# A change to a kernel

A Trainium2 kernel in Tile. Each change is traced through the code before it is run; then its result is given, and at the end why.

## The inputs

The reference program's inputs, by name, type and shape:

~~~text
x: float32 [16, 256, 256]
ctx_1024: float32 [16, 120, 256]
L0_attn_W_KQV: float32 [768, 256]
L0_attn_W_O: float32 [256, 256]
L0_xattn_Wq: float32 [256, 256]
L0_xattn_bq: float32 [256]
L0_xattn_Wk: float32 [256, 256]
L0_xattn_bk: float32 [256]
L0_xattn_Wv: float32 [256, 256]
L0_xattn_bv: float32 [256]
L0_xattn_Wo: float32 [256, 256]
L0_xattn_bo: float32 [256]
L0_ffn_Wq: float32 [256, 512]
L0_ffn_bq: float32 [512]
L0_ffn_K1: float32 [64, 32]
L0_ffn_K2: float32 [64, 32]
L0_ffn_W_up: float32 [16384, 256]
L0_ffn_W_down: float32 [16384, 256]
L1_attn_ocr_context: float32 [4, 512, 256]
L1_attn_Wq: float32 [256, 256]
L1_attn_bq: float32 [256]
L1_attn_Wk: float32 [256, 256]
L1_attn_bk: float32 [256]
L1_attn_Wv: float32 [256, 256]
L1_attn_bv: float32 [256]
L1_attn_Wo: float32 [256, 256]
L1_attn_bo: float32 [256]
L1_attn_ocr_bias: float32 [256]
L1_xattn_w_cq: float32 [256]
L1_xattn_b_cq: float32 []
L1_xattn_w_c: float32 [256]
L1_xattn_b_c: float32 []
L1_xattn_w_q: float32 [256]
L1_xattn_b_q: float32 []
L1_xattn_W_l: float32 [256, 1024]
L1_xattn_b_l: float32 [256]
L1_ffn_W1: float32 [8, 256, 1024]
L1_ffn_b1: float32 [8, 1024]
L1_ffn_W2: float32 [8, 1024, 256]
L1_ffn_b2: float32 [8, 256]
L1_ffn_Wr: float32 [256, 8]
L1_ffn_br: float32 [8]
~~~

## The kernel

This version passes the check below. Parts that the changes do not touch are left out, as marked.

~~~python
import math
from contextlib import ExitStack
from collections import deque
from itertools import zip_longest
import concourse.bass as bass
import concourse.tile as tile
from concourse import mybir
from concourse._compat import with_exitstack
from concourse.masks import make_identity
F32 = mybir.dt.float32
U32 = mybir.dt.uint32
AF = mybir.ActivationFunctionType
ALU = mybir.AluOpType
AX = mybir.AxisListType
PSUM = bass.MemoryType.PSUM
P = 128
D = 256
S = 256
NH = 16
DH = 16
HG, HR = 4, 32
NQ = 120
EPS = 1e-5
NEG = -1.0e30
LOWEST = -3.0e38
PH, PK, PT = 8, 64, 10
PS = 13
HS = PH * PS
NHI, NLO = 128, 32
NE, FF = 8, 1024
R_W, R_FIRST, R_TOKEN, RW = 256, 258, 259, 260
WX = 2 * FF + FF // P + FF // P * D
C_XBQ, C_XBK, C_PBQ, C_ABQ, C_OCR, C_ABK, C_XBV, C_ABV, C_WCQ, C_WC, C_WQ = 0, 4, 8, 12, 16, 20, 24, 26, 28, 30, 32
N_COLV = C_WQ + 2
R_XBO, R_ABO, R_BL, R_BR, R_SC = 0, 256, 512, 768, 776
N_ROWV = R_SC + 3
@with_exitstack
def tile_decoder(ctx: ExitStack, tc: tile.TileContext, a: dict, out: bass.AP):
    nc = tc.nc
    B = a["x"].shape[0]
    NT = 2 * B
    CAP = B * S
    serial = [0]
    def T(pool, shape, tag, dt=F32, bufs=None):
        serial[0] += 1
        return pool.tile(shape, dt, tag=tag, name=f"{tag}_{serial[0]}", bufs=bufs)
    def pool(stack, name, bufs=1, space=None):
        kw = {} if space is None else {"space": space}
        return stack.enter_context(tc.tile_pool(name=name, bufs=bufs, **kw))
# ... lines 50 to 62 left out
    def col(c, n=1):
        return colv[:, c : c + n]
    def row(c, n):
        return rowv[:, c - R_BR : c - R_BR + n]
    def long_row(pool_, c):
        t = T(pool_, [1, D], "long_row")
        nc.scalar.dma_start(t, a["rowv"][:, c : c + D])
        return t
    xt = []
    def moments(wk, mean_var, x):
        st = T(wk, [P, 6], "bnst")
        nc.vector.bn_stats(st, x)
        nc.vector.bn_aggr(mean_var, st)
    def normalized(wk, b):
        xn = T(wk, [P, 2, D], "xn")
        for t in range(2):
            i = 2 * b + t
            nc.vector.tensor_scalar(
                xn[:, t, :], xt[b][:, t, :], mv[:, i, 0:1], rstd[:, i : i + 1], ALU.subtract, ALU.mult
            )
        return xn
    def fresh(wk, b, group=4):
        if b % group == 0:
            ts = range(2 * b, 2 * (b + group))
            for i in ts:
                moments(wk, mv[:, i, :], xt[i // 2][:, i % 2, :])
            std = T(wk, [P, 2 * group], "std")
            nc.scalar.activation(std, mv[:, ts.start : ts.stop, 1], AF.Sqrt, bias=eps)
            nc.vector.reciprocal(rstd[:, ts.start : ts.stop], std)
        return normalized(wk, b)
    def transposed(ps, xn, dst):
        pt = T(ps, [P, 2, 2, P], "t1")
        for dc in range(2):
            for t in range(2):
                nc.tensor.transpose(pt[:, dc, t, :], xn[:, t, dc * P : (dc + 1) * P], ident)
        nc.scalar.copy(dst, pt.rearrange("p c t n -> p c (t n)"))
    def project(o, w, c0, n, rhs, stop=True):
        for dc in range(2):
            nc.tensor.matmul(o, lhsT=w[:, dc, c0 : c0 + n], rhs=rhs[:, dc, :], start=dc == 0, stop=stop and dc == 1)
    def project_rows(o, xT, tok, w, c0, n, bias=None):
        nr = o.shape[0]
        if bias is not None:
            nc.tensor.matmul(o, lhsT=ones[:, 0:nr], rhs=bias, start=True, stop=False)
        for dc in range(2):
            nc.tensor.matmul(
                o, lhsT=xT[:, dc, tok], rhs=w[:, dc, c0 : c0 + n], start=bias is None and dc == 0, stop=dc == 1
            )
# ... lines 110 to 115 left out
                def others_go(k):
                    while k and others:
                        g = others.popleft()
                        if next(g, 0) is None:
                            others.append(g)
                            k -= 1
# ... lines 122 to 139 left out
    class Attention:
        def __init__(self, pools, prepare, ready, kts, causal=None, qbias=None, w=None, badd=None, then=None):
            self.wk, self.ps, self.psa, self.psb = pools
            self.prepare_, self.ready_, self.kts, self.causal, self.then = prepare, ready, kts, causal, then
            self.qbias, self.w, self.badd = qbias, w, badd
            self.c = {}
        def stages(self):
            return [self.prepare, self.ready, self.maxima, self.weigh, self.values, self.finish]
        def prepare(self, b):
            c = self.c[b] = {}
            yield from self.prepare_(b, c)
            nc.gpsimd.memset(c["q"][:, :, :, DH : DH + 1], 0.0)
            if self.badd is not None:
                nc.gpsimd.tensor_tensor(xt[b], xt[b], self.badd.unsqueeze(1).to_broadcast([P, 2, D]), ALU.add)
        def ready(self, b):
            c = self.c[b]
            yield from self.ready_(b, c)
            if "kT" not in c:
                c["kT"] = T(self.wk, [P, HG, S], "kT", bufs=3)
                yield from self.turned(c["kT"], c["k"])
            c["qT"] = T(self.wk, [P, HG, S], "qT", bufs=2)
            yield from self.turned(c["qT"], c["q"], self.qbias)
# ... lines 162 to 179 left out
        def scores(self, sc, lhs, ls, rhs, rs, g0, ng, rp):
            def one(r, g):
                rows_ = slice(HR * (rp + r), HR * (rp + r + 1))
                nc.tensor.matmul(
                    sc[0 : ls.stop - ls.start, r, g, 0 : rs.stop - rs.start],
                    lhsT=lhs[rows_, g0 + g, ls],
                    rhs=rhs[rows_, g0 + g, rs],
                    start=True,
                    stop=True,
                )
            return [lambda r=r, g=g: one(r, g) for g in range(ng) for r in range(2)]
# ... lines 191 to 241 left out
                            def after(sc=sc, pT=pT, kt=kt, kn=kn, ng=ng):
                                nc.scalar.activation(pT[0:kn], sc[0:kn], AF.Exp, scale=1.0 / math.sqrt(DH))
                                if self.causal is not None:
                                    own = pT[:, :, :, 0:P]
                                    nc.gpsimd.affine_select(
                                        own, own, pattern=[[0, 2], [0, ng], [1, P]], compare_op=ALU.is_ge, fill=0.0,
                                        base=0, channel_multiplier=-1,
                                    )
# ... lines 250 to 285 left out
        def finish(self, b):
# ... lines 287 to 303 left out
            del self.c[b]
    def ringed(pool_, shape, tag, n, value):
        ring = []
        for i in range(n):
            t = T(pool_, shape, f"{tag}{i}")
            nc.gpsimd.memset(t, value)
            ring.append(t)
        return ring
    def folded(st_pool, tmp, pb, w, bv, bo):
        bvb = T(tmp, [P, 2, P], "bvb")
        nc.vector.tensor_copy(bvb, col(bv, 2).unsqueeze(2).to_broadcast([P, 2, P]))
        for c in range(2):
            nc.tensor.matmul(pb, lhsT=bvb[:, c, :], rhs=w[:, c, :], start=c == 0, stop=False)
        nc.tensor.matmul(pb, lhsT=ones, rhs=long_row(tmp, bo), start=False, stop=True)
        r = T(st_pool, [P, D], "brow")
        nc.vector.tensor_copy(r, pb)
        return r
    def batch_of(dram, b):
        return dram[b * S : (b + 1) * S, :].rearrange("(t p) d -> p t d", p=P)
# ... lines 323 to 325 left out
    with ExitStack() as st:
# ... lines 327 to 351 left out
        def self_prepare(b, c):
# ... lines 353 to 356 left out
            for t in range(2):
                ts = slice(t * P, (t + 1) * P)
                pp = T(ps, [P, 2 * NH, 2, half], "t1")
                project_rows(pp.rearrange("p h s d -> p (h s d)"), xnT, ts, wa, 0, 2 * D)
                ra = T(wk, [P, 2 * NH, 2, half], "ra", bufs=1)
                rb = T(wk, [P, 2 * NH, 2, half], "rb", bufs=1)
# ... lines 363 to 385 left out
            for t in range(2):
                project_rows(pv[:, t, :], xnT, slice(t * P, (t + 1) * P), wa, 2 * D, D)
            nc.scalar.copy(v[:, :, :, 0:DH], pv.rearrange("p t (h d) -> p t h d", h=NH))
            yield
        def nothing(b, c):
            yield from ()
        def cross_prepare(b, c):
            cT = T(wk, [P, 2, NQ], "cT")
            nc.sync.dma_start(cT, a["ctxT"][b].rearrange("(c p) q -> p c q", p=P))
            xnT = T(wk, [P, 2, S], "xnT")
            transposed(ps, fresh(wk, b), xnT)
            yield
            q, v = c["q"], c["v"] = qs[(b + B) % 4], vs[(b + B) % 5]
            pq = T(ps, [P, 2, D], "t1")
            for t in range(2):
                project_rows(pq[:, t, :], xnT, slice(t * P, (t + 1) * P), wx, 0, D)
            nc.scalar.copy(q[:, :, :, 0:DH], pq.rearrange("p t (h d) -> p t h d", h=NH))
            c["cT"] = cT
# ... lines 404 to 417 left out
        def put_by(b):
            for t in range(2):
                moments(wk, mv[:, 2 * b + t, :], xt[b][:, t, :])
            nc.sync.dma_start(batch_of(xs, b), xt[b])
# ... lines 422 to 431 left out
        def both(i):
            return lambda v: layers[v // B].stages()[i](v % B)
        run([both(i) for i in range(6)], 2 * B, lambda v: 2 if v - 2 < B else 3)
    TS = 2 * P
    NTL = 2 * CAP // TS + NE - 1
    with ExitStack() as st:
        w6 = pool(st, "w6")
        s6 = st.enter_context(ExitStack())
        w3 = pool(s6, "w3")
        ps = pool(s6, "ps3", 1, PSUM)
        four = T(pool(s6, "four", 1, PSUM), [P, 4, 512], "four")
        state = {"turn": 0, "held": set(), "wanted": False, "heads": False}
        def part_of(i, shape):
            n = math.prod(shape[1:])
            names = "abc"[: len(shape) - 1]
            u = four[0 : shape[0], i, 0:n]
            if len(names) == 1:
                return u
            return u.rearrange(f"p ({' '.join(names)}) -> p {' '.join(names)}", **dict(zip(names, shape[1:])))
        def bank(shape, hold=False):
            held = state["held"]
            while len(held) == 4 or hold and state["wanted"]:
                yield
            i = next(k % 4 for k in range(state["turn"], state["turn"] + 4) if k % 4 not in held)
            state["turn"] = i + 1
            if hold:
                held.add(i)
                return part_of(i, shape), i
            return part_of(i, shape)
        def drop(i):
            state["held"].discard(i)
        def all_banks():
            state["wanted"] = True
            while state["held"]:
                yield
            state["wanted"] = False
        wq = T(w3, [P, 2, PH * PK], "wq")
        nc.sync.dma_start(wq, a["p_wq"].rearrange("(c p) e -> p c e", p=P))
        keys12 = T(w3, [P, 2 * P], "keys12")
        nc.sync.dma_start(keys12, a["p_keys"])
        wa = T(w3, [P, 2, 5 * D], "wa")
        nc.scalar.dma_start(wa, a["l1a_w"].rearrange("(c p) e -> p c e", p=P))
        wl = T(w3, [P, 8, D], "wl")
# ... lines 475 to 478 left out
        nc.scalar.dma_start(b2, a["m_b2"])
        def iota_(pool_, shape, tag, step, base=0, by_row=0):
            t = T(pool_, [P, shape], tag)
            nc.gpsimd.iota(
                t, pattern=[[step, shape]], base=base, channel_multiplier=by_row, allow_small_or_imprecise_dtypes=True
            )
            return t
# ... lines 486 to 490 left out
        tiles = iota_(w6, NTL, "tiles", 1)
# ... lines 492 to 498 left out
        with ExitStack() as su:
            tmp = pool(su, "tmp")
            along = iota_(tmp, P, "along", 1)
            nc.vector.tensor_scalar(before_me, along, part, None, ALU.is_gt)
            pb = part_of(0, [P, D])
            nc.tensor.matmul(pb, lhsT=ones, rhs=long_row(tmp, R_BL), start=True, stop=True)
            nc.vector.tensor_copy(badd, pb)
            wao = wa[:, :, 4 * D : 5 * D]
            brow = folded(w3, tmp, part_of(1, [P, D]), wao, C_ABV, R_ABO)
        NBD = P + 2
        band_at = (0, P - 2)
# ... lines 510 to 519 left out
        NC = 16
        L = 4
        STEPS = NLO // L
        NA, NB = 2 * PT, (PT - 2) * 3
        X = {}
        sc = T(wk, [P, 2 * PH, PK], "sc")
        def fetch(b):
            X[b] = T(wk, [P, 2, D], "x", bufs=7)
            nc.sync.dma_start(X[b], batch_of(xs, b))
        def front(u, res):
# ... lines 530 to 535 left out
            for dc in range(2):
                nc.tensor.transpose(pt[:, dc, :], xn[:, dc * P : (dc + 1) * P], ident)
            xnT = res["xnT"] = T(wk, [P, 2, P], "xnT", bufs=5)
            nc.scalar.copy(xnT, pt)
            yield
            pq = T(ps, [P, 4, P], "hid")
            for c in range(4):
                project(pq[:, c, :], wq, c * P, P, xnT)
            qT = T(wk, [P, 4, P], "qT")
            for c in range(4):
# ... lines 546 to 574 left out
        def choice(res):
# ... lines 576 to 580 left out
            def halves(u):
                return (
                    u[:, :, 0:NA].rearrange("p h (i j) -> p h i j", j=PT),
                    u[:, :, NA : NA + NB].rearrange("p h (i j) -> p h i j", j=3),
                )
# ... lines 586 to 621 left out
            X = T(wk, [P, 3, PH, NA + NB], "X")
            nc.vector.tensor_tensor(X[:, 0], on, ex, ALU.mult)
            for k in range(2):
                for o, m, (i0, i1, nj) in zip(halves(X[:, 1 + k]), halves(on), parts):
                    w = ix4[:, :, 0, i0:i1].unsqueeze(3) if k == 0 else ix4[:, :, 1, 0:nj].unsqueeze(2)
                    nc.vector.tensor_tensor(o, m, w.to_broadcast([P, PH, i1 - i0, nj]), ALU.mult)
            yield
# ... lines 629 to 631 left out
            def at(i, j):
                return i * PT + j if i < 2 else NA + (i - 2) * 3 + j
            def cells(i, j, n=1):
                return Xf[:, :, at(i, j) : at(i, j) + n]
# ... lines 636 to 653 left out
        def turned(slots):
            wij = T(ps, [HS, 3, P], "wij")
            for i in range(3):
                nc.tensor.transpose(wij[:, i, :], slots[:, i].rearrange("p h s -> p (h s)"), ident)
            w = T(wk, [HS, P], "w", bufs=2)
            nc.scalar.copy(w, wij[:, 0, :])
            return wij, w
        def places(turned, c):
            wij, w = turned
            cs = slice(c * NC, (c + 1) * NC)
            hot = []
            for k in (1, 2):
                t = T(wk, [HS, NC, PK], f"hot{k}", bufs=2)
                nc.vector.tensor_tensor(
                    t,
                    wij[:, k, cs].unsqueeze(2).to_broadcast([HS, NC, PK]),
                    iota[0:HS].unsqueeze(1).to_broadcast([HS, NC, PK]),
                    ALU.is_equal,
                )
                hot.append(t)
            nc.gpsimd.tensor_tensor(
                hot[1], hot[1], w[:, cs].unsqueeze(2).to_broadcast([HS, NC, PK]), ALU.mult
            )
            return hot
        def spread(gate, hot, c):
            hi, hj = hot
            pg = T(ps, [NHI, NC, NLO], "t")
            for t in range(NC):
                for q in range(4):
                    i0, j0 = (q // 2) * NLO, (q % 2) * NLO
                    nc.tensor.matmul(
                        pg[q * NLO : (q + 1) * NLO, t, :],
                        lhsT=hi[:, t, i0 : i0 + NLO],
                        rhs=hj[:, t, j0 : j0 + NLO],
                        start=True,
                        stop=True,
                    )
            nc.scalar.copy(gate[:, :, c * NC : (c + 1) * NC].rearrange("p l t -> p t l"), pg)
        LAG = 2
        AHEAD = 2
        down, up = deque(), deque()
        def load(n):
            for parts, name, shape, i in ((down, "dn", [P, 2, L, NHI], n), (up, "up", [NHI, L, D], n - LAG)):
                if 0 <= i < NT * STEPS:
                    t = T(wk, shape, name, bufs=AHEAD + 1)
                    nc.sync.dma_start(t, a[f"p_{name}"][i % STEPS])
                    parts.append(t)
        def hidden(u, s, held):
            unit = units[u]
            if s < STEPS:
                load(u * STEPS + s + AHEAD)
                dn = down.popleft().rearrange("p c l e -> p c (l e)")
                ph = T(ps, [NHI, L, P], "hid")
                for i in range(L):
                    project(ph[:, i, :], dn, i * NHI, NHI, unit["xnT"])
                hg = T(wk, [NHI, L, P], "hg", bufs=LAG + 1)
                nc.scalar.activation(hg, ph, AF.Gelu)
                nc.gpsimd.tensor_tensor(hg, hg, unit["gate"][:, s * L : (s + 1) * L, :], ALU.mult)
                held.append(hg)
        def summed(u, s, acc, held):
            if s >= LAG:
                hg = held.pop(0)
                w_up = up.popleft()
                for i in range(L):
                    l = (s - LAG) * L + i
                    nc.tensor.matmul(acc, lhsT=hg[:, i, :], rhs=w_up[:, i, :], start=l == 0, stop=l == NLO - 1)
        def normalization(x, name):
            mvb = T(wk, [P, 2, 2], f"mv_{name}")
            for t in range(2):
                moments(wk, mvb[:, t, :], x[:, t, :])
            r = T(wk, [P, 2], f"rstd_{name}")
            nc.scalar.activation(r, mvb[:, :, 1], AF.Sqrt, bias=eps)
            return mvb, r
        def normal(x, mvb, r, name):
            nc.vector.reciprocal(r, r)
            xn = T(wk, [P, 2, D], f"{name}", bufs=3 if name == "a" else 5)
            for t in range(2):
                nc.vector.tensor_scalar(
                    xn[:, t, :], x[:, t, :], mvb[:, t, 0:1], r[:, t : t + 1], ALU.subtract, ALU.mult
                )
            return xn
        def features_first(xn, tag, bufs):
            pt = yield from bank([P, 2, 2, P])
            for dc in range(2):
                for t in range(2):
                    nc.tensor.transpose(pt[:, dc, t, :], xn[:, t, dc * P : (dc + 1) * P], ident)
            xnT = T(wk, [P, 2, S], tag, bufs=bufs)
            nc.scalar.copy(xnT, pt.rearrange("p c t n -> p c (t n)"))
            return xnT
        def band_group(g, xnT, ao):
            hs = slice(HG * g, HG * (g + 1))
            def queries(pt):
                for t in range(2):
                    nc.tensor.transpose(
                        pt[:, t * P : (t + 1) * P], q_all[:, t, hs, :].rearrange("p h r -> p (h r)"), ident
                    )
            def score(lhs, rhs):
                for j in range(2):
                    for r in range(HG):
                        rr = slice(HR * r, HR * (r + 1))
                        nc.tensor.matmul(
                            four[:, r, j * S : (j + 1) * S], lhsT=lhs[rr, j * P : (j + 1) * P], rhs=rhs[rr, :],
                            start=True, stop=True,
                        )
            pk = yield from bank([P, 2, S])
            project(pk[:, 0, :], wa, D + g * P, P, xnT)
            queries(pk[:, 1, :])
            kT = T(wk, [P, S], "kT", bufs=2)
            nc.scalar.activation(kT, pk[:, 0, :], AF.Identity, bias=col(C_ABK + g))
            qT = T(wk, [P, S], "qgT")
            nc.scalar.activation(qT, pk[:, 1, :], AF.Identity, bias=qb[:, g : g + 1])
            yield
            yield
            yield from all_banks()
            score(qT, kT)
            state["held"].update(range(4))
            yield
            nc.vector.tensor_reduce(
                q_all[:, :, hs, DH].rearrange("p t r -> p r t"), four.rearrange("p r (t k) -> p r t k", t=2),
                AX.X, ALU.max,
            )
            state["held"].clear()
            yield
            pt = yield from bank([P, S])
            queries(pt)
            qmT = T(wk, [P, S], "qmT")
            nc.scalar.activation(qmT, pt, AF.Identity, bias=qb[:, g : g + 1])
            yield
            yield
            yield from all_banks()
            score(kT, qmT)
            pT = T(wk, [P, HG, 2, S], "pT")
            for kt in range(2):
                nc.scalar.activation(
                    pT[:, :, kt, :], four[:, :, kt * S : (kt + 1) * S], AF.Exp, scale=1.0 / math.sqrt(DH)
                )
                own = pT[:, :, kt, band_at[kt] : band_at[kt] + NBD]
                nc.gpsimd.tensor_tensor(
                    own, own, bandf[:, kt, :].unsqueeze(1).to_broadcast([P, HG, NBD]), ALU.mult
                )
            yield
            yield
            yield
            oT = yield from bank([P, S])
            for kt in range(2):
                for r in range(HG):
                    nc.tensor.matmul(
                        oT[HR * r : HR * (r + 1), :], lhsT=v_all[:, kt, HG * g + r, :], rhs=pT[:, r, kt, :],
                        start=kt == 0, stop=kt == 1,
                    )
            oS = T(wk, [P, S], "oS")
            nc.scalar.copy(oS, oT)
            yield
            yield
            o, i_o = yield from bank([P, 2, HG, HR], True)
            for t in range(2):
                nc.tensor.transpose(
                    o[:, t].rearrange("p h r -> p (h r)"), oS[:, t * P : (t + 1) * P], ident
                )
            yield
            rs = T(wk, [P, 2, HG], "rs")
            nc.vector.reciprocal(rs, o[:, :, :, DH])
            for t in range(2):
                nc.vector.tensor_tensor(
                    ao[:, t, hs, :], o[:, t, :, 0:DH], rs[:, t].unsqueeze(2).to_broadcast([P, HG, DH]), ALU.mult
                )
            drop(i_o)
        BETWEEN = 9
        def band(b):
            x = X[b]
            cx = T(wk, [NQ, D], "cx", bufs=2)
            nc.sync.dma_start(cx, a["ctx"][b])
            cT = T(wk, [P, 2, NQ], "cT", bufs=2)
            nc.sync.dma_start(cT, a["ctxT"][b].rearrange("(c p) q -> p c q", p=P))
            mvb, r = normalization(x, "a")
            yield
            xn = normal(x, mvb, r, "a")
            nc.gpsimd.tensor_tensor(x, x, brow.unsqueeze(1).to_broadcast([P, 2, D]), ALU.add)
            yield
            xnT = yield from features_first(xn, "a", 3)
            yield
            yield
            while state["heads"]:
                yield
            state["heads"] = True
            for i, to in ((0, q_all), (3, v_all)):
                pq = yield from bank([P, 2, D])
                for t in range(2):
                    project_rows(pq[:, t, :], xnT, slice(t * P, (t + 1) * P), wa, i * D, D)
                nc.scalar.copy(to[:, :, :, 0:DH], pq.rearrange("p t (h d) -> p t h d", h=NH))
                if i == 0:
                    nc.gpsimd.memset(q_all[:, :, :, DH : DH + 1], 0.0)
                yield
            yield
            ao = T(wk, [P, 2, D], "a", bufs=3).rearrange("p t (h d) -> p t h d", d=DH)
            groups, n = [], 0
            while groups or n <= BETWEEN * (HG - 1):
                if n % BETWEEN == 0 and n < BETWEEN * HG:
                    groups.append(band_group(n // BETWEEN, xnT, ao))
                groups = [g for g in groups if next(g, 0) is None]
                n += 1
                yield
            state["heads"] = False
            pt = yield from bank([P, 2, 2, P])
            for t in range(2):
                aof = ao[:, t].rearrange("p h d -> p (h d)")
                for k in range(2):
                    nc.tensor.transpose(pt[:, k, t, :], aof[:, k * P : (k + 1) * P], ident)
            aoT = T(wk, [P, 2, S], "a", bufs=3)
            nc.scalar.copy(aoT, pt.rearrange("p k t n -> p k (t n)"))
            yield
            yield
            y, i_y = yield from bank([P, 2, D], True)
            for t in range(2):
                project_rows(y[:, t], aoT, slice(t * P, (t + 1) * P), wao, 0, D)
            yield
            nc.vector.tensor_add(x, x, y)
            drop(i_y)
            going.append(flow(b, x, cx, cT))
        def flow(b, x, cx, cT):
            qc = T(wk, [P, 2, NQ], "qc")
            for dc in range(2):
                nc.gpsimd.tensor_scalar(
                    qc[:, dc, :], cT[:, dc, :], col(C_WCQ + dc), col(C_WC + dc), ALU.mult, ALU.add
                )
            mvb, r = normalization(x, "f")
            yield
            xn = normal(x, mvb, r, "f")
            nc.gpsimd.tensor_tensor(x, x, badd.unsqueeze(1).to_broadcast([P, 2, D]), ALU.add)
            pr, i_pr = yield from bank([1, NQ], True)
            for dc in range(2):
                nc.tensor.matmul(pr, lhsT=col(C_WQ + dc), rhs=cT[:, dc, :], start=dc == 0, stop=dc == 1)
            yield
            qrow = T(wk, [1, NQ], "qrow")
            nc.vector.tensor_scalar(qrow, pr, bsum, None, ALU.add)
            drop(i_pr)
            xnT = yield from features_first(xn, "f", 5)
            yield
            yield
            nm = T(wk, [P, 2], "nm")
            e = T(wk, [P, 2, NQ], "e")
            z = T(wk, [P, 2], "z")
            p_s, i_p_s = yield from bank([P, 2, NQ], True)
            for t in range(2):
                project_rows(p_s[:, t], xnT, slice(t * P, (t + 1) * P), qc, 0, NQ, qrow)
            yield
            nc.vector.tensor_reduce(nm, p_s, AX.X, ALU.max, negate=True)
            for t in range(2):
                nc.scalar.activation(
                    e[:, t], p_s[:, t], AF.Exp, bias=nm[:, t : t + 1], accum_out=z[:, t : t + 1]
                )
            drop(i_p_s)
            yield
            pm, i_pm = yield from bank([1, 2, P], True)
            for t in range(2):
                nc.tensor.matmul(pm[:, t, :], lhsT=nm[:, t : t + 1], rhs=ident, start=True, stop=True)
            yield
            nc.vector.reciprocal(z, z)
            for t in range(2):
                nc.scalar.activation(e[:, t], e[:, t], AF.Copy, scale=z[:, t : t + 1])
            low = T(wk, [1, 1], "low")
            nc.vector.tensor_reduce(low, pm, AX.XY, ALU.min)
            be = T(wk, [1, 2, P], "be")
            bz = T(wk, [1, 1], "bz")
            nc.scalar.activation(be, pm, AF.Exp, bias=low, scale=-1.0, accum_out=bz)
            drop(i_pm)
            yield
            nc.vector.reciprocal(bz, bz)
            pt = yield from bank([NQ, 2, P])
            for t in range(2):
                nc.tensor.transpose(pt[:, t, :], e[:, t], ident)
            aT = T(wk, [NQ, 2, P], "aT")
            nc.scalar.copy(aT, pt)
            yield
            pb = yield from bank([P, 2])
            for t in range(2):
                nc.tensor.matmul(pb[:, t : t + 1], lhsT=be[:, t, :], rhs=bz, start=True, stop=True)
            batt = T(wk, [P, 2], "batt")
            nc.scalar.copy(batt, pb)
            yield
            pc, i_pc = yield from bank([P, 2, S], True)
            for dc in range(2):
                nc.tensor.matmul(
                    pc[:, dc, :], lhsT=cx[:, dc * P : (dc + 1) * P], rhs=aT.rearrange("p t n -> p (t n)"),
                    start=True, stop=True,
                )
            att = T(wk, [P, 2, S], "f", bufs=5)
# ... lines 941 to 944 left out
                    nc.tensor.matmul(
                        pd[:, dc : dc + 1], lhsT=xn[:, t, dc * P : (dc + 1) * P], rhs=batt[:, t : t + 1],
                        start=t == 0, stop=t == 1,
                    )
            q2c = T(wk, [P, 2], "q2c")
            nc.scalar.copy(q2c, pd)
            yield
            both = T(wk, [P, 2, S], "f", bufs=5)
            nc.vector.tensor_tensor(both, xnT, pc, ALU.mult)
            drop(i_pc)
            wb = T(wk, [P, 2, D], "f", bufs=5)
            for dc in range(2):
                nc.vector.scalar_tensor_tensor(
                    wb[:, dc, :], wl[:, 6 + dc, :], q2c[:, dc : dc + 1], wl[:, dc, :], ALU.mult, ALU.add
                )
            yield
            y, i_y = yield from bank([P, 2, D], True)
            parts = [(u, w, c) for u, w in ((att, wl[:, 2:4]), (both, wl[:, 4:6]), (xnT, wb)) for c in range(2)]
            for t in range(2):
                for i, (u, w, c) in enumerate(parts):
                    nc.tensor.matmul(
                        y[:, t], lhsT=u[:, c, t * P : (t + 1) * P], rhs=w[:, c, :], start=i == 0, stop=i == 5
                    )
                yield
            nc.vector.tensor_add(x, x, y)
            drop(i_y)
            mvb, r = normalization(x, "r")
            yield
            nc.vector.reciprocal(r, r)
            shift = T(wk, [P, 2], "shift")
            nc.vector.scalar_tensor_tensor(shift, mvb[:, :, 0], -1.0, r, ALU.mult, ALU.mult)
            xr = T(wk, [P, 2, RW], "xr")
            for t in range(2):
                nc.scalar.activation(
                    xr[:, t, 0:D], x[:, t, :], AF.Identity, bias=shift[:, t : t + 1], scale=r[:, t : t + 1]
                )
            yield
            yield
            xT = yield from features_first(xr[:, :, 0:D], "f", 5)
            yield
            yield
            pl, i_pl = yield from bank([P, 2, NE], True)
            for t in range(2):
                project_rows(pl[:, t], xT, slice(t * P, (t + 1) * P), wr, 0, NE, row(R_BR, NE))
            yield
            def over(u):
                return u.unsqueeze(2).to_broadcast([P, 2, NE])
            red = T(wk, [P, 2], "red")
            rw = T(wk, [P, 2, NE], "rw")
            nc.vector.tensor_reduce(red, pl, AX.X, ALU.max)
            nc.vector.tensor_tensor(rw, pl, over(red), ALU.subtract)
            drop(i_pl)
            nc.scalar.activation(rw, rw, AF.Exp)
            yield
            nc.vector.tensor_reduce(red, rw, AX.X, ALU.add)
            nc.vector.reciprocal(red, red)
            nc.vector.tensor_tensor(rw, rw, over(red), ALU.mult)
            top = T(wk, [P, 2, 8], "top")
            topi = T(wk, [P, 2, 8], "topi", U32)
            for t in range(2):
                nc.vector.max(out=top[:, t, :], in_=rw[:, t, :])
            for t in range(2):
                nc.vector.max_index(out=topi[:, t, :], in_max=top[:, t, :], in_values=rw[:, t, :])
# ... lines 1008 to 1010 left out
            for k in range(2):
                nc.vector.tensor_tensor(
                    pick[:, k], over(first[:, k]), iota8.unsqueeze(1).to_broadcast([P, 2, NE]), ALU.is_equal
                )
            either = T(wk, [P, 2, NE], "either")
            nc.vector.tensor_add(either, pick[:, 0], pick[:, 1])
            yield
            nc.vector.tensor_tensor(rw, rw, either, ALU.mult)
            nc.vector.tensor_reduce(red, rw, AX.X, ALU.add)
            nc.vector.reciprocal(red, red)
            nc.vector.tensor_tensor(rw, rw, over(red), ALU.mult)
            pr, i_pr = yield from bank([P, 2, 2, NE], True)
            for i, w in enumerate((before_me, all_ones)):
                nc.tensor.matmul(pr[:, i], lhsT=w, rhs=either, start=True, stop=True)
            yield
            pt = yield from bank([NE, 2, P])
            for t in range(2):
                nc.tensor.transpose(pt[:, t, :], rw[:, t, :], ident)
            rT = T(wk, [NE, 2, P], "rT")
            nc.scalar.copy(rT, pt)
            now = free.pop()
            then = T(w6, [P, 2, NE], f"free{(b + 1) % 2}")
            free.append(then)
            nc.vector.tensor_add(now[:, 1], now[:, 0], pr[:, 1, 0])
            nc.vector.tensor_add(then[:, 0], now[:, 1], pr[:, 1, 1])
# ... lines 1036 to 1039 left out
            for i, u in enumerate((place, rw)):
                for k in range(2):
                    nc.vector.tensor_tensor(got[:, i, k], pick[:, k], u, ALU.mult)
            slot = T(wk, [P, 2, 2], "slot")
            nc.vector.tensor_reduce(slot, got[:, 0], AX.X, ALU.add)
            nc.vector.tensor_reduce(
                xr[:, :, R_W : R_W + 2].rearrange("p t k -> p k t"), got[:, 1], AX.X, ALU.add
            )
            sloti = T(wk, [P, 2, 2], "sloti", U32)
            nc.vector.tensor_copy(sloti, slot)
            nc.vector.tensor_copy(xr[:, :, R_FIRST], first[:, 0])
            nc.gpsimd.iota(
                xr[:, :, R_TOKEN], pattern=[[P, 2]], base=b * S, channel_multiplier=1,
                allow_small_or_imprecise_dtypes=True,
            )
            for t in range(2):
# ... lines 1056 to 1058 left out
                        out_offset=bass.IndirectOffsetOnAxis(ap=sloti[:, k, t : t + 1], axis=0),
                        in_=xr[:, t, :],
                        in_offset=None,
                    )
                    tc.declare_no_dep(ins.ins, group="rows", reason="no two tokens have one place")
                    tc.add_to_no_dep_group("rows", ins.ins)
            yield
            yield
            y, i_y = yield from bank([P, 2, D], True)
            for t in range(2):
                nc.tensor.matmul(y[:, t], lhsT=rT[:, t, :], rhs=b2, start=True, stop=True)
            yield
            nc.vector.tensor_add(x, x, y)
            drop(i_y)
# ... lines 1073 to 1078 left out
        std = T(wk, [P, NT], "std")
        nc.scalar.activation(std, mv[:, :, 1], AF.Sqrt, bias=eps)
        nc.vector.reciprocal(rstd, std)
        nc.vector.scalar_tensor_tensor(shift, mv[:, :, 0], -1.0, rstd, ALU.mult, ALU.mult)
        units, going = {}, []
        def later():
            for g in list(going):
                if next(g, 0) is not None:
                    going.remove(g)
        def add(u, acc):
            b, t = divmod(u, 2)
            nc.vector.tensor_add(X[b][:, t, :], X[b][:, t, :], acc)
            if t == 1:
                going.append(band(b))
        acc, fronting = None, iter(())
        with tc.manual_schedule(engines={mybir.EngineType.PE, mybir.EngineType.DVE}):
            for v in range(-1, NT + 3):
                if v == -1:
                    fetch(0)
                if v % 2 and v + 3 < NT:
                    fetch((v + 3) // 2)
                for k in (v + 1, v):
                    if 0 <= k < NT:
                        units.setdefault(k, {})
                listing = lists(units[v]) if 0 <= v < NT else iter(())
                choosing = choice(units[v - 1]) if 0 <= v - 1 < NT else iter(())
                before, fronting = fronting, front(v + 1, units[v + 1]) if v + 1 < NT else iter(())
                spreading, summing = units.get(v - 2), units.get(v - 3)
                if spreading is not None:
                    spreading["gate"] = T(wk, [NHI, NLO, P], "gate", bufs=2)
                held = []
                if v == 2:
                    for n in range(AHEAD):
                        load(n)
                for s in range(STEPS):
                    if s == 0 and v >= 4:
                        add(v - 4, acc)
                    if s == 0 and spreading is not None:
                        hot = places(spreading["turned"], 0)
                    if s == LAG and summing is not None:
                        acc = T(ps, [P, D], "acc")
                    if summing is not None:
                        hidden(v - 3, s, held)
                    later()
                    now = hot if spreading is not None else None
                    if s < STEPS - 1 and spreading is not None:
                        hot = places(spreading["turned"], s + 1)
                    if summing is not None:
                        summed(v - 3, s, acc, held)
                    later()
                    next(choosing, None)
                    if s in (0, 2, 3, 5):
                        next(before if s == 0 else fronting, None)
                    if spreading is not None:
                        spread(spreading["gate"], now, s)
                    if s == STEPS - 1 and 0 <= v - 1 < NT:
                        units[v - 1]["turned"] = turned(units[v - 1]["slots"])
                    later()
                    next(listing, None)
                if summing is not None:
                    for s in range(STEPS, STEPS + LAG):
                        if v == NT + 2:
                            load((v - 3) * STEPS + s + AHEAD)
                        summed(v - 3, s, acc, held)
                    del units[v - 3]
            add(NT - 1, acc)
            while going:
                later()
        count = T(w6, [P, NE], "count")
        nc.vector.tensor_sub(count, free[0][:, 0], regions)
        s6.close()
        ws = pool(st, "ws", 2)
        wk = pool(st, "wk6", 2)
# ... lines 1152 to 1166 left out
        def by_tile(u):
            return u.unsqueeze(1).to_broadcast([P, NTL, NE])
        def of_tile(u, n=NE):
            return u.unsqueeze(2).to_broadcast([P, NTL, n])
# ... lines 1171 to 1173 left out
        nc.vector.tensor_reduce(et, past, AX.X, ALU.add)
        nc.vector.tensor_scalar(et, et, float(NE - 1), None, ALU.min)
        eti = T(w6, [P, NTL], "eti", U32)
        nc.vector.tensor_copy(eti, et)
# ... lines 1178 to 1192 left out
        nc.vector.tensor_scalar(ct, ct, -1.0, None, ALU.add)
        nc.vector.tensor_tensor(rank, rank, of_tile(ct, 2), ALU.min)
        nc.vector.tensor_scalar(rank, rank, 0.0, None, ALU.max)
        nc.vector.scalar_tensor_tensor(rank, of_tile(et, 2), float(CAP), rank, ALU.mult, ALU.add)
        source = T(w6, [P, NTL, 2], "source", U32)
# ... lines 1198 to 1265 left out
    def cols(u):
        return np.asarray(u).reshape(-1, P).T
    def rows(*us):
        return np.concatenate([np.asarray(u).reshape(1, -1) for u in us], axis=1)
# ... lines 1270 to 1273 left out
    def by_rows(u, behind=0.0):
        u = np.asarray(u)
        r = np.zeros((*u.shape[:-1], NH, HR), f)
        r[..., 0:DH] = u.reshape(*u.shape[:-1], NH, DH)
        r[..., DH] = behind
        return r.reshape(*u.shape[:-1], NH * HR)
    def qkvo(layer):
        w = [np.asarray(v[f"{layer}_W{n}"]).T for n in "qkvo"]
        return np.concatenate([w[0], by_rows(w[1]), w[2], w[3]], axis=1)
# ... lines 1283 to 1350 left out
def kernel(**inputs):
# ... lines 1352 to 1356 left out
    aps = {
        n: nc.dram_tensor(f"in_{n}", u.shape, mybir.dt.from_np(u.dtype), kind="ExternalInput").ap()
        for n, u in arrays.items()
    }
    shape = arrays["x"].shape
    n = shape[0] * shape[1]
    out = nc.dram_tensor("out_y", (n + P, D), F32, kind="ExternalOutput").ap()
# ... lines 1364 to 1368 left out
~~~

## The check

Each version is built for the chip and then run in the instruction-level simulator with its race detector on. The run must end, and the outputs must be finite and agree with the reference within bounds. A version can fail by a data race, a semaphore race, a deadlock, NaN or inf, wrong values, a read of memory that it has not written, or a refusal by the build. The simulator fills memory that was never written with NaN and refuses most reads of bytes that still belong to an earlier tile. Tile gives a tile its slot at its first write; tiles of one tag take their slots in the order in which the code first writes them, while other ready work may be reordered; a deadlock over slots is found when the kernel is built.

## Change 1, to the kernel above

~~~diff
--- before.py
+++ after.py
@@ -440,7 +440,9 @@
         w3 = pool(s6, "w3")
         ps = pool(s6, "ps3", 1, PSUM)
         four = T(pool(s6, "four", 1, PSUM), [P, 4, 512], "four")
-        state = {"turn": 0, "held": set(), "wanted": False, "heads": False}
+        state = {"slot": 0, "turn": 0, "wanted": False, "heads": False, "more": True}
+        HELD = 1 << 30
+        free_at = [0] * 4
         def part_of(i, shape):
             n = math.prod(shape[1:])
             names = "abc"[: len(shape) - 1]
@@ -449,22 +451,23 @@
                 return u
             return u.rearrange(f"p ({' '.join(names)}) -> p {' '.join(names)}", **dict(zip(names, shape[1:])))
         def bank(shape, hold=False):
-            held = state["held"]
-            while len(held) == 4 or hold and state["wanted"]:
-                yield
-            i = next(k % 4 for k in range(state["turn"], state["turn"] + 4) if k % 4 not in held)
+            while state["wanted"] or min(free_at) > state["slot"]:
+                yield
+            i = next(k % 4 for k in range(state["turn"], state["turn"] + 4) if free_at[k % 4] <= state["slot"])
             state["turn"] = i + 1
-            if hold:
-                held.add(i)
-                return part_of(i, shape), i
-            return part_of(i, shape)
+            free_at[i] = HELD if hold else state["slot"] + READ
+            return (part_of(i, shape), i) if hold else part_of(i, shape)
         def drop(i):
-            state["held"].discard(i)
+            free_at[i] = state["slot"] + READ
         def all_banks():
-            state["wanted"] = True
-            while state["held"]:
+            while max(free_at) > state["slot"]:
+                state["wanted"] = True
                 yield
             state["wanted"] = False
+        def pause(n):
+            for _ in range(n):
+                yield
+        READ, READ_ALL, COPIED, TAKEN, WEIGHED = 2, 4, 3, 2, 5
         wq = T(w3, [P, 2, PH * PK], "wq")
         nc.sync.dma_start(wq, a["p_wq"].rearrange("(c p) e -> p c e", p=P))
         keys12 = T(w3, [P, 2 * P], "keys12")
@@ -705,6 +708,8 @@
                 dn = down.popleft().rearrange("p c l e -> p c (l e)")
                 ph = T(ps, [NHI, L, P], "hid")
                 for i in range(L):
+                    if i == L // 2:
+                        yield
                     project(ph[:, i, :], dn, i * NHI, NHI, unit["xnT"])
                 hg = T(wk, [NHI, L, P], "hg", bufs=LAG + 1)
                 nc.scalar.activation(hg, ph, AF.Gelu)
@@ -762,26 +767,25 @@
             nc.scalar.activation(kT, pk[:, 0, :], AF.Identity, bias=col(C_ABK + g))
             qT = T(wk, [P, S], "qgT")
             nc.scalar.activation(qT, pk[:, 1, :], AF.Identity, bias=qb[:, g : g + 1])
-            yield
-            yield
+            yield from pause(COPIED)
             yield from all_banks()
             score(qT, kT)
-            state["held"].update(range(4))
+            free_at[:] = [HELD] * 4
             yield
             nc.vector.tensor_reduce(
                 q_all[:, :, hs, DH].rearrange("p t r -> p r t"), four.rearrange("p r (t k) -> p r t k", t=2),
                 AX.X, ALU.max,
             )
-            state["held"].clear()
-            yield
+            free_at[:] = [state["slot"] + READ] * 4
+            yield from pause(TAKEN)
             pt = yield from bank([P, S])
             queries(pt)
             qmT = T(wk, [P, S], "qmT")
             nc.scalar.activation(qmT, pt, AF.Identity, bias=qb[:, g : g + 1])
-            yield
-            yield
+            yield from pause(COPIED)
             yield from all_banks()
             score(kT, qmT)
+            free_at[:] = [state["slot"] + READ_ALL] * 4
             pT = T(wk, [P, HG, 2, S], "pT")
             for kt in range(2):
                 nc.scalar.activation(
@@ -791,9 +795,7 @@
                 nc.gpsimd.tensor_tensor(
                     own, own, bandf[:, kt, :].unsqueeze(1).to_broadcast([P, HG, NBD]), ALU.mult
                 )
-            yield
-            yield
-            yield
+            yield from pause(WEIGHED)
             oT = yield from bank([P, S])
             for kt in range(2):
                 for r in range(HG):
@@ -801,10 +803,10 @@
                         oT[HR * r : HR * (r + 1), :], lhsT=v_all[:, kt, HG * g + r, :], rhs=pT[:, r, kt, :],
                         start=kt == 0, stop=kt == 1,
                     )
+            state["heads"] = g < HG - 1
             oS = T(wk, [P, S], "oS")
             nc.scalar.copy(oS, oT)
-            yield
-            yield
+            yield from pause(COPIED)
             o, i_o = yield from bank([P, 2, HG, HR], True)
             for t in range(2):
                 nc.tensor.transpose(
@@ -818,7 +820,7 @@
                     ao[:, t, hs, :], o[:, t, :, 0:DH], rs[:, t].unsqueeze(2).to_broadcast([P, HG, DH]), ALU.mult
                 )
             drop(i_o)
-        BETWEEN = 9
+        BETWEEN = 12
         def band(b):
             x = X[b]
             cx = T(wk, [NQ, D], "cx", bufs=2)
@@ -826,13 +828,12 @@
             cT = T(wk, [P, 2, NQ], "cT", bufs=2)
             nc.sync.dma_start(cT, a["ctxT"][b].rearrange("(c p) q -> p c q", p=P))
             mvb, r = normalization(x, "a")
-            yield
+            yield from pause(TAKEN)
             xn = normal(x, mvb, r, "a")
             nc.gpsimd.tensor_tensor(x, x, brow.unsqueeze(1).to_broadcast([P, 2, D]), ALU.add)
-            yield
+            yield from pause(TAKEN)
             xnT = yield from features_first(xn, "a", 3)
-            yield
-            yield
+            yield from pause(COPIED)
             while state["heads"]:
                 yield
             state["heads"] = True
@@ -845,15 +846,18 @@
                     nc.gpsimd.memset(q_all[:, :, :, DH : DH + 1], 0.0)
                 yield
             yield
+            yield
             ao = T(wk, [P, 2, D], "a", bufs=3).rearrange("p t (h d) -> p t h d", d=DH)
-            groups, n = [], 0
-            while groups or n <= BETWEEN * (HG - 1):
-                if n % BETWEEN == 0 and n < BETWEEN * HG:
-                    groups.append(band_group(n // BETWEEN, xnT, ao))
+            groups, n, wait = [], 0, 0
+            while groups or n < HG:
+                if wait <= 0 and n < HG:
+                    groups.append(band_group(n, xnT, ao))
+                    n += 1
+                    wait = BETWEEN if state["more"] else 2 * BETWEEN // 3
                 groups = [g for g in groups if next(g, 0) is None]
-                n += 1
-                yield
-            state["heads"] = False
+                wait -= 1
+                yield
+            yield
             pt = yield from bank([P, 2, 2, P])
             for t in range(2):
                 aof = ao[:, t].rearrange("p h d -> p (h d)")
@@ -861,8 +865,7 @@
                     nc.tensor.transpose(pt[:, k, t, :], aof[:, k * P : (k + 1) * P], ident)
             aoT = T(wk, [P, 2, S], "a", bufs=3)
             nc.scalar.copy(aoT, pt.rearrange("p k t n -> p k (t n)"))
-            yield
-            yield
+            yield from pause(COPIED)
             y, i_y = yield from bank([P, 2, D], True)
             for t in range(2):
                 project_rows(y[:, t], aoT, slice(t * P, (t + 1) * P), wao, 0, D)
@@ -877,9 +880,10 @@
                     qc[:, dc, :], cT[:, dc, :], col(C_WCQ + dc), col(C_WC + dc), ALU.mult, ALU.add
                 )
             mvb, r = normalization(x, "f")
-            yield
+            yield from pause(TAKEN)
             xn = normal(x, mvb, r, "f")
             nc.gpsimd.tensor_tensor(x, x, badd.unsqueeze(1).to_broadcast([P, 2, D]), ALU.add)
+            yield
             pr, i_pr = yield from bank([1, NQ], True)
             for dc in range(2):
                 nc.tensor.matmul(pr, lhsT=col(C_WQ + dc), rhs=cT[:, dc, :], start=dc == 0, stop=dc == 1)
@@ -888,8 +892,7 @@
             nc.vector.tensor_scalar(qrow, pr, bsum, None, ALU.add)
             drop(i_pr)
             xnT = yield from features_first(xn, "f", 5)
-            yield
-            yield
+            yield from pause(COPIED)
             nm = T(wk, [P, 2], "nm")
             e = T(wk, [P, 2, NQ], "e")
             z = T(wk, [P, 2], "z")
@@ -903,7 +906,7 @@
                     e[:, t], p_s[:, t], AF.Exp, bias=nm[:, t : t + 1], accum_out=z[:, t : t + 1]
                 )
             drop(i_p_s)
-            yield
+            yield from pause(TAKEN)
             pm, i_pm = yield from bank([1, 2, P], True)
             for t in range(2):
                 nc.tensor.matmul(pm[:, t, :], lhsT=nm[:, t : t + 1], rhs=ident, start=True, stop=True)
@@ -917,20 +920,20 @@
             bz = T(wk, [1, 1], "bz")
             nc.scalar.activation(be, pm, AF.Exp, bias=low, scale=-1.0, accum_out=bz)
             drop(i_pm)
-            yield
+            yield from pause(COPIED)
             nc.vector.reciprocal(bz, bz)
             pt = yield from bank([NQ, 2, P])
             for t in range(2):
                 nc.tensor.transpose(pt[:, t, :], e[:, t], ident)
             aT = T(wk, [NQ, 2, P], "aT")
             nc.scalar.copy(aT, pt)
-            yield
+            yield from pause(TAKEN)
             pb = yield from bank([P, 2])
             for t in range(2):
                 nc.tensor.matmul(pb[:, t : t + 1], lhsT=be[:, t, :], rhs=bz, start=True, stop=True)
             batt = T(wk, [P, 2], "batt")
             nc.scalar.copy(batt, pb)
-            yield
+            yield from pause(COPIED)
             pc, i_pc = yield from bank([P, 2, S], True)
             for dc in range(2):
                 nc.tensor.matmul(
@@ -948,7 +951,7 @@
                     )
             q2c = T(wk, [P, 2], "q2c")
             nc.scalar.copy(q2c, pd)
-            yield
+            yield from pause(TAKEN)
             both = T(wk, [P, 2, S], "f", bufs=5)
             nc.vector.tensor_tensor(both, xnT, pc, ALU.mult)
             drop(i_pc)
@@ -957,7 +960,7 @@
                 nc.vector.scalar_tensor_tensor(
                     wb[:, dc, :], wl[:, 6 + dc, :], q2c[:, dc : dc + 1], wl[:, dc, :], ALU.mult, ALU.add
                 )
-            yield
+            yield from pause(TAKEN)
             y, i_y = yield from bank([P, 2, D], True)
             parts = [(u, w, c) for u, w in ((att, wl[:, 2:4]), (both, wl[:, 4:6]), (xnT, wb)) for c in range(2)]
             for t in range(2):
@@ -969,7 +972,7 @@
             nc.vector.tensor_add(x, x, y)
             drop(i_y)
             mvb, r = normalization(x, "r")
-            yield
+            yield from pause(TAKEN)
             nc.vector.reciprocal(r, r)
             shift = T(wk, [P, 2], "shift")
             nc.vector.scalar_tensor_tensor(shift, mvb[:, :, 0], -1.0, r, ALU.mult, ALU.mult)
@@ -978,11 +981,9 @@
                 nc.scalar.activation(
                     xr[:, t, 0:D], x[:, t, :], AF.Identity, bias=shift[:, t : t + 1], scale=r[:, t : t + 1]
                 )
-            yield
-            yield
+            yield from pause(COPIED)
             xT = yield from features_first(xr[:, :, 0:D], "f", 5)
-            yield
-            yield
+            yield from pause(COPIED)
             pl, i_pl = yield from bank([P, 2, NE], True)
             for t in range(2):
                 project_rows(pl[:, t], xT, slice(t * P, (t + 1) * P), wr, 0, NE, row(R_BR, NE))
@@ -995,7 +996,7 @@
             nc.vector.tensor_tensor(rw, pl, over(red), ALU.subtract)
             drop(i_pl)
             nc.scalar.activation(rw, rw, AF.Exp)
-            yield
+            yield from pause(COPIED)
             nc.vector.tensor_reduce(red, rw, AX.X, ALU.add)
             nc.vector.reciprocal(red, red)
             nc.vector.tensor_tensor(rw, rw, over(red), ALU.mult)
@@ -1014,7 +1015,7 @@
                 )
             either = T(wk, [P, 2, NE], "either")
             nc.vector.tensor_add(either, pick[:, 0], pick[:, 1])
-            yield
+            yield from pause(TAKEN)
             nc.vector.tensor_tensor(rw, rw, either, ALU.mult)
             nc.vector.tensor_reduce(red, rw, AX.X, ALU.add)
             nc.vector.reciprocal(red, red)
@@ -1022,7 +1023,7 @@
             pr, i_pr = yield from bank([P, 2, 2, NE], True)
             for i, w in enumerate((before_me, all_ones)):
                 nc.tensor.matmul(pr[:, i], lhsT=w, rhs=either, start=True, stop=True)
-            yield
+            yield from pause(TAKEN)
             pt = yield from bank([NE, 2, P])
             for t in range(2):
                 nc.tensor.transpose(pt[:, t, :], rw[:, t, :], ident)
@@ -1062,8 +1063,7 @@
                     )
                     tc.declare_no_dep(ins.ins, group="rows", reason="no two tokens have one place")
                     tc.add_to_no_dep_group("rows", ins.ins)
-            yield
-            yield
+            yield from pause(COPIED)
             y, i_y = yield from bank([P, 2, D], True)
             for t in range(2):
                 nc.tensor.matmul(y[:, t], lhsT=rT[:, t, :], rhs=b2, start=True, stop=True)
@@ -1082,6 +1082,7 @@
         nc.vector.scalar_tensor_tensor(shift, mv[:, :, 0], -1.0, rstd, ALU.mult, ALU.mult)
         units, going = {}, []
         def later():
+            state["slot"] += 1
             for g in list(going):
                 if next(g, 0) is not None:
                     going.remove(g)
@@ -1117,8 +1118,8 @@
                         hot = places(spreading["turned"], 0)
                     if s == LAG and summing is not None:
                         acc = T(ps, [P, D], "acc")
-                    if summing is not None:
-                        hidden(v - 3, s, held)
+                    for _ in hidden(v - 3, s, held) if summing is not None else (0,):
+                        later()
                     later()
                     now = hot if spreading is not None else None
                     if s < STEPS - 1 and spreading is not None:
@@ -1142,6 +1143,7 @@
                         summed(v - 3, s, acc, held)
                     del units[v - 3]
             add(NT - 1, acc)
+            state["more"] = False
             while going:
                 later()
         count = T(w6, [P, NE], "count")
~~~

### Trace

1. Hunks in order.
   - State: `held` goes; `slot`, `more`, `HELD` and `free_at` (one entry per bank of `four`) arrive.
   - `bank`, `drop` and `all_banks` now work on slot times. `pause` and the constants READ=2, READ_ALL=4, COPIED=3, TAKEN=2, WEIGHED=5 are new.
   - `hidden` becomes a generator with one yield after two of its four projections (tag `hid`).
   - `band_group`: new pauses, `free_at` set around both scores, `heads` cleared after the last group's `oT`.
   - `band`: BETWEEN 12, a countdown `wait`, new pauses.
   - placeholder
   - `later` counts slots; the main loop drives `hidden`; `more` goes False at the end.
   - No tile shape, tag, `bufs`, DMA or operand changes.

2. Names. `READ` is bound after `bank` and `drop` are defined, but both first run inside `later()`, long after. `pause` is a plain generator. `next(k % 4 ...)` cannot run dry: it follows `min(free_at) <= slot`. No printed line still uses `state["held"]`. Closed for the printed lines.

3. `hidden`. `for _ in hidden(v - 3, s, held) if summing is not None else (0,)` parses as a conditional iterable. With s = 0..7 below STEPS = 8 the generator yields once, `later()` runs, then projections 2 and 3, Gelu, the multiply and `held.append(hg)` follow when the loop asks again. `summed` comes after. Does anything write `ph` in the gap? `later` runs only band and flow generators, which use `four`. `front`, the printed other user of `hid`, is advanced elsewhere. Each projection closes its own start/stop group before the gap. Clean; every s now has four slots, and a v has 32.

4. Is bank reuse a data hazard, now that time replaces a held set? A non-held bank's reader is emitted before the generator yields again: `nc.scalar.copy(oS, oT)`, `nc.scalar.copy(aT, pt)`, the `pq` copy. Held banks end with `drop` after the reader, e.g. `nc.vector.tensor_add(x, x, y)` then `drop(i_y)`. The first score keeps `[HELD] * 4` until `tensor_reduce` is written; the second emits both Exp reads in the same step. So program order never overwrites an unread value, and `four` is one Tile tile whose accesses get their waits. The Trainium skill's PSUM page warns that two engines in one bank and quadrant collide; those waits separate them. Numbers chosen for READ do not change that.

5. `heads`. Groups are polled oldest first, so group 3 cannot take its `oT` bank ahead of group 2. The last assignment is therefore `3 < 3`, False. After it, group 3 no longer reads `q_all` or `v_all`. The next band's copies into `q_all` and `v_all` follow in program order, and Tile orders them behind the `oT` matmuls. Safe. `heads` stays True between groups 0 and 2.

6. Can the generators starve for ever? `bank` now refuses every request while `wanted`, and `all_banks` wants every bank free. A flow that holds one bank and asks for another is stuck if `wanted` rises between. Two places: `pr` is held over `pause(TAKEN)` and then `pt = yield from bank([NE, 2, P])`; and `pc` is held while `pd` is obtained (that line is left out). Formerly a non-held request passed while `wanted`. This needs the schedule by hand.

7. A band's slots, uncontended: 1 moments, 3 `normal`, 5 features, 8 heads, `pq` at 8 and 9, groups from 12. Group 0: `pk` 12, score 15, reduce 16, `queries` 18, score 21 (banks free at 25), `oT` 26. Group 1 is ready at 24, gets `pk` at 25, scores at 28 and 34; group 2 at 41 and 47; group 3 at 54 and 60. Period 64 slots (two v). The flow of the previous band starts about slot 12.

8. Flow against those groups: `pr` 18, features 19, `p_s` 25, `pm` 31, `pt` 38, `pb` 40, `pc` 45, `y` 53, features 60, `pl` 67. Its `pb`, `pc` and `y` push the groups' last scores to 57 and 63. At 45 the four banks serve group 1's `o`, group 2's `pt`, `pc` and `pd`, so `pd`, if taken through `bank`, is granted at once. `pl` 67, pick 71, second `pr` 73, `pt` 75. The next band's first `all_banks` is at 64 + 15 = 79. No group asks between 73 and 75, so the cycle does not form on this trip.

9. Do later trips drift into it? The flow's last `y` and the band's `y` push the next first score to 81. On later trips the second `pr`/`pt` come at 77/79. That is `pt` at 79, against `all_banks` at 79. There the flow is older in `going` than the new band, so it is polled first and takes `pt` before `wanted` is set. The start stays at about 16. The margin is thin on those trips, yet holds with the printed yields; lines left out near `pick` could shift it if they yield.

10. Last band. `more` is False, so groups are offered every 8 slots. Group 1's `pk` lands at t+8, group 0's second score at t+10, group 1's score at t+14, group 0's `oT` and group 1's `queries` at t+17, in that order by polling. The preceding flow still needs several bank windows before its second `pr`, by which time the last scores are past. `while going` then ends.

11. Slot cycles with PE and DVE in written order. `qgT`: group 0 reads its copy at t+3 (score), group 1 writes at t+8 or later. `pT`: the older group's `oT` is polled before the younger's `queries`, hence before its Exp. `kT` has two. Tag `a`, three: the next band's `xn` (frame 3) finds the old `xn` released, its `xnT` (5) finds the old `xnT` released after group 3's projection, `aoT` takes the new `xn`'s place after its transposes at 5, and the next `ao` is first written near slot 32, when the old one has been transposed. Tag `f`, five: `xT` is the sixth of a flow, after `y` has read `att`, `both` and `wb`; the next flow's `xn` comes after `pl`. `cx`/`cT`: two later bands reuse them after `pc` is written.

12. `X`, seven: fetched at v = 2b−3, band at 2b+5, flow over in 2b+9, so between six and seven live. Fits.

13. Weighing. Values, ordering and slots hold on the printed lines. The only real exposure is the hold-and-request under `wanted` at `pr`/`pt`, which would loop for ever while building. The hand schedule keeps it clear: the first `all_banks` of the next band falls at 79, and `pt` is requested no later than 79 by an older generator. The forecast is a pass, with a hang as the main alternative.

Verdict before the run: it passes the check (chance of passing: 75 in 100).

### Result

The version passed the check. It also gave the right result on a Trainium2 chip.

## Why change 1 passed

A near version deadlocked:

~~~text
DeadlockException: Deadlock detected!
Tile qc_5949_44973 (needed by I-44974, InstTensorScalarPtr from kernel.py::879) is waiting for a slot of tag 'qc' of pool 'wk3' (bufs=1); all of that tag's slots are held by qc_5902_44671.
Tile kT_5921_44774 (needed by I-44775, InstActivation from kernel.py::767) is waiting for a slot of tag 'kT' of pool 'wk3' (bufs=2); all of that tag's slots are held by kT_5909_44707, kT_5919_44766.
If the tiles on a line above must be live at the same time, raise bufs= for their tag or give some of them another tag.
  line 1366, in kernel: with tile.TileContext(nc) as tc:
~~~

From that version to this one:

~~~diff
--- before.py
+++ after.py
@@ -854,5 +854,5 @@
                     groups.append(band_group(n, xnT, ao))
                     n += 1
-                    wait = BETWEEN if state["more"] else BETWEEN // 2
+                    wait = BETWEEN if state["more"] else 2 * BETWEEN // 3
                 groups = [g for g in groups if next(g, 0) is None]
                 wait -= 1
~~~

The place that the message names is `kT`, `bufs=2`, in the last band, when `more` is False. A group's `kT` is needed until its second score, `score(kT, qmT)`. The fourth group's `pk` copy must therefore not come before group 1's second score.

With `2 * BETWEEN // 3` = 8, uncontended, groups are offered at slots 0, 8, 16, 24. Group 0's second score falls at 10 and group 2's `pk` at 17; group 1's second score falls at 23 and group 3's `pk` at 30. Each slot is released in time.

With `BETWEEN // 2` = 6 (offers at 0, 6, 12, 18), group 1's first score is at 13, group 2 gets `pk` at 16, and group 3 gets a bank at 18. Group 1's second score comes only at 22, since group 0 takes and holds a bank for its `o` at 19. The copy into `kT_5921` waits for a slot of `kT_5909` or `kT_5919`. The score that would free one overwrites all of `four`, including the `pk` that this copy reads: a cycle. Likely these tiles are groups 1, 2 and 3: 5919 and 5921 leave room for one `qgT` between them, as this schedule has it. `qc` is likely a bystander: its last printed reader, the `p_s` matmul, is in the same written PE order.

The deciding rule, slots freed only after their last reader, comes from the message and the code.

The trace in hindsight. The forecast was right, but the decisive `kT` count was not made. Step 13 is false: "The only real exposure is the hold-and-request under `wanted`". The near run deadlocked over `kT`, with `wait` 6 instead of 8.

Step 10's printed slots recount correctly (8, 10, 14, 17) and supply half the proof: group 0's second score at 10 precedes group 2's `pk`, which recounts to 17 but which the step does not name. It stops before group 3, where 23 precedes 30. Step 11 closed the tag with "`kT` has two", without counting lifetimes.

Steps 8 and 9 rested partly on left-out lines, and step 10's flow timing on a guess. The pass settles the `pr`/`pt` doubt for the built schedule.

To carry over. When a change alters the spacing of interleaved groups under a manual engine order, count for each tag with few `bufs` whether the group that reuses a slot is written before the old tile's last reader is issued, in the drain spacing as well as the steady one.
